# A change to a kernel

A Trainium2 kernel in Tile for eight cores. Each change is traced through the code before it is run; then its result is given, and at the end why.

## The inputs

From the reference program:

~~~python
kernel_name = 'mk_prb_d1_jaxref_r8_a74348'
~~~

The reference program's inputs, by name, type and shape, before any split over the cores:

~~~text
L0_attn_x: bfloat16 [8, 512, 128]
L0_attn_Wqkv: bfloat16 [384, 128]
L0_attn_bqkv: bfloat16 [384]
L0_attn_Wo: bfloat16 [128, 128]
L0_attn_bo: bfloat16 [128]
L0_ffn_Wqkv: bfloat16 [6, 128, 3072]
L0_ffn_q_scale: bfloat16 [6, 64]
L0_ffn_k_scale: bfloat16 [6, 64]
L0_ffn_Wo: bfloat16 [6, 1024, 128]
L0_ffn_ln_g: bfloat16 [6, 128]
L0_ffn_ln_b: bfloat16 [6, 128]
L0_ffn_W1: bfloat16 [6, 128, 682]
L0_ffn_b1: bfloat16 [6, 682]
L0_ffn_W2: bfloat16 [6, 341, 128]
L0_ffn_b2: bfloat16 [6, 128]
~~~

## The kernel

This version passes the check below.

~~~python
import math
import numpy as np
import concourse.bass as bass
import concourse.tile as tile
from concourse import mybir
BF = mybir.dt.bfloat16
F32 = mybir.dt.float32
A = mybir.AluOpType
AF = mybir.ActivationFunctionType
NPBF = mybir.dt.np(BF)
DEPTH, NH, DH, S, D, NI = 6, 16, 64, 512, 128, 341
MB = [(0, 128), (128, 128), (256, 85)]
HT = 256
def input_shard_spec():
    return {"L0_attn_x": (("core_a", "core_b", "hbm"), None, None)}
def _tables():
    half = np.arange(0, DH, 2, dtype=np.float64)
    inv_freq = 1.0 / 10000.0 ** (half / DH)
    t = np.arange(S, dtype=np.float64)
    fr = t[:, None] * inv_freq[None, :]
    base = (half + 0.4 * DH) / (1.4 * DH)
    sc = base[None, :] ** ((t[:, None] - S // 2) / 16.0)
    cos, sin = np.cos(fr).T, np.sin(fr).T
    sc = sc.T
    tab = np.stack([cos * sc, sin * sc, cos / sc, sin / sc], 0)
    tab = np.concatenate([tab, tab, tab, tab], 1)
    return tab.astype(NPBF)
def _masks():
    p = np.arange(128) % 64
    i = np.arange(32)
    ok = (p[:, None] >= i[None, :]) & (p[:, None] <= i[None, :] + 32)
    m = np.where(ok, 0.0, -1e30).astype(np.float32)
    full = np.broadcast_to(m[:, None, None, None, :], (128, 2, 4, 2, 32)).copy()
    first = full.copy()
    first[0:32, 0, :, 0, :] = -1e30
    return np.stack([full, first], 0).reshape(2, 128, 512).astype(NPBF)
def kernel(tc, ins, outs):
    nc = tc.nc
    out = outs[0]
    PS = bass.MemoryType.PSUM
    tabD = nc.inline_tensor(_tables(), name="rot_tables")
    maskD = nc.inline_tensor(_masks(), name="band_masks")
    identD = nc.inline_tensor(np.eye(128).astype(NPBF), name="ident_bf")
    identFD = nc.inline_tensor(np.eye(128).astype(np.float32), name="ident_f32")
    cenD = nc.inline_tensor((np.eye(128) - 1.0 / 128).astype(NPBF), name="center")
    e4 = np.zeros((128, 32), np.float32)
    for p in range(128):
        e4[p, p // 32::4] = 1.0
    e4D = nc.inline_tensor(e4.astype(NPBF), name="onehot_pair")
    bc = np.zeros((128, 4, 128), np.float32)
    for hg in range(4):
        for p in range(128):
            bc[32 * hg + p // 32, hg, p] = 1.0
    bcD = nc.inline_tensor(bc.astype(NPBF), name="onehot_bcast")
    oh = np.zeros((128, 4, 32), np.float32)
    for pr in range(4):
        oh[0:64, pr, pr::8] = 1.0
        oh[64:128, pr, 4 + pr::8] = 1.0
    ohD = nc.inline_tensor(oh.astype(NPBF), name="onehot_head")
    import contextlib
    st = contextlib.ExitStack()
    with st:
        cst = st.enter_context(tc.tile_pool(name="cst", bufs=1))
        wp = st.enter_context(tc.tile_pool(name="wp", bufs=2))
        kp = st.enter_context(tc.tile_pool(name="kp", bufs=2))
        sb = st.enter_context(tc.tile_pool(name="sb", bufs=2))
        sm = st.enter_context(tc.tile_pool(name="sm", bufs=2))
        gen = st.enter_context(tc.tile_pool(name="gen", bufs=3, space=PS))
        pss = st.enter_context(tc.tile_pool(name="pss", bufs=4, space=PS))
        pnd = st.enter_context(tc.tile_pool(name="pnd", bufs=1, space=PS))
        def act(*a, **k):
            return nc.scalar.activation(*a, **k)
        def after(later, earlier):
            tc.add_manual_dep(later.ins, earlier.ins.name,
                              mybir.DependencyInfo(mybir.DependencyClass.NoSync, mybir.DependencyReason.DATA), reason="order")
        drp = st.enter_context(tc.tile_pool(name="drp", bufs=4, space=bass.MemoryType.DRAM))
        nc.scalar.preload_act_table_set("natural_log_exp_and_others")
        x_tok = cst.tile([128, 4, 128], BF, name="x_tok")
        nc.sync.dma_start(x_tok[:], ins["L0_attn_x"][0].rearrange("(c p) d -> p c d", p=128))
        ident = cst.tile([128, 128], BF, name="ident")
        nc.sync.dma_start(ident[:], identD[:, :])
        identF = cst.tile([128, 128], F32, name="identF")
        nc.sync.dma_start(identF[:], identFD[:, :])
        wqkv, wo, w1, w2 = [], [], [], []
        Wq, Wod, W1d, W2d = ins["L0_ffn_Wqkv"], ins["L0_ffn_Wo"], ins["L0_ffn_W1"], ins["L0_ffn_W2"]
        def load_layer(l):
            t = wp.tile([128, 3072], BF, name="wqkv_", tag="wqkv")
            for half in range(2):
                nc.sync.dma_start(t[:, 1024 * half:1024 * half + 1024].rearrange("p (h j) -> p h j", j=32),
                                  Wq[l][:, 0:2048].rearrange("p (h x j) -> p x h j", x=2, j=32)[:, half])
            nc.sync.dma_start(t[:, 2048:3072], Wq[l][:, 2048:3072])
            wqkv.append(t)
            t = wp.tile([128, 8, 128], BF, name="wo_", tag="wo")
            nc.sync.dma_start(t[:], Wod[l].rearrange("(p r) d -> r p d", r=128))
            wo.append(t)
            t = wp.tile([128, 682], BF, name="w1_", tag="w1")
            nc.sync.dma_start(t[:], W1d[l])
            w1.append(t)
            t = wp.tile([128, 3, 128], BF, name="w2_", tag="w2")
            nc.sync.dma_start(t[:, 0:2, :], W2d[l][0:256].rearrange("(m r) d -> r m d", r=128))
            nc.sync.dma_start(t[0:85, 2, :], W2d[l][256:341])
            w2.append(t)
        load_layer(0)
        tabs = cst.tile([128, 4, S], BF, name="tabs")
        nc.sync.dma_start(tabs[:], tabD[:, :, :].rearrange("k p t -> p k t"))
        vp = cst.tile([6, 13, 128], BF, name="vp")
        nc.vector.memset(vp[:], 0.0)
        qs, ks = ins["L0_ffn_q_scale"], ins["L0_ffn_k_scale"]
        for i, src in ((0, qs), (2, ks)):
            for half in range(2):
                nc.scalar.dma_start(vp[:, i + half, :].rearrange("l (g j) -> l g j", j=32),
                                    src[:, 32 * half:32 * half + 32].unsqueeze(1).to_broadcast([6, 4, 32]))
        nc.scalar.dma_start(vp[:, 4, :], ins["L0_ffn_ln_g"][:, :])
        nc.scalar.dma_start(vp[:, 5, :], ins["L0_ffn_ln_b"][:, :])
        nc.scalar.dma_start(vp[:, 6, :], ins["L0_ffn_b2"][:, :])
        b1 = ins["L0_ffn_b1"]
        for m, (o, n) in enumerate(MB):
            nc.scalar.dma_start(vp[:, 7 + m, 0:n], b1[:, o:o + n])
            nc.scalar.dma_start(vp[:, 10 + m, 0:n], b1[:, NI + o:NI + o + n])
        masks = cst.tile([128, 2, 512], BF, name="masks")
        nc.sync.dma_start(masks[:], maskD[:, :, :].rearrange("k p t -> p k t"))
        e4t = cst.tile([128, 32], BF, name="e4t")
        nc.sync.dma_start(e4t[:], e4D[:, :])
        bct = cst.tile([128, 4, 128], BF, name="bct")
        nc.sync.dma_start(bct[:], bcD[:, :, :])
        oht = cst.tile([128, 4, 32], BF, name="oht")
        nc.sync.dma_start(oht[:], ohD[:, :, :])
        cen = cst.tile([128, 128], BF, name="cen")
        nc.sync.dma_start(cen[:], cenD[:, :])
        o128 = cst.tile([128, 128], BF, name="o128")
        nc.vector.memset(o128[:], 1.0 / 128)
        eps = cst.tile([128, 1], F32, name="eps")
        nc.vector.memset(eps[:], 1e-5)
        nb32 = cst.tile([128, 1], F32, name="nb32")
        nc.vector.memset(nb32[:], -32.0 * math.log(2.0))
        nb64 = cst.tile([128, 1], F32, name="nb64")
        nc.vector.memset(nb64[:], -64.0 * math.log(2.0))
        wm = cst.tile([128, 3, 128], BF, name="wm")
        nc.scalar.dma_start(wm[:], ins["L0_attn_Wqkv"][:, :].rearrange("(k p) d -> p k d", p=128))
        wom = cst.tile([128, 16, 32], BF, name="wom")
        nc.gpsimd.memset(wom[:], 0.0)
        nc.scalar.dma_start(wom[:, :, 0:8], ins["L0_attn_Wo"][:, :].rearrange("o (r e) -> o r e", e=8))
        bqk = cst.tile([128, 2, 16], BF, name="bqk")
        nc.gpsimd.memset(bqk[:], 0.0)
        bm = ins["L0_attn_bqkv"][:].rearrange("(r c) -> c r", c=24)
        for g in range(4):
            for i in range(2):
                with nc.allow_non_contiguous_dma(reason="small bias"):
                    nc.scalar.dma_start(bqk[32 * g:32 * g + 8, i, :], bm[8 * i:8 * i + 8, :])
        bv = cst.tile([128, 4, 8], BF, name="bv")
        bvs = ins["L0_attn_bqkv"][:].rearrange("(b g c) -> g b c", g=4, c=24)
        for g in range(4):
            nc.scalar.dma_start(bv[32 * g:32 * g + 32, :, :], bvs[g:g + 1, :, 16:24].to_broadcast([32, 4, 8]))
        bo = cst.tile([128, 1], BF, name="bo")
        nc.scalar.dma_start(bo[:], ins["L0_attn_bo"][:].unsqueeze(1))
        X = [cst.tile([128, S], F32, name=f"X{i}") for i in range(2)]
        xs = [cst.tile([128, S], BF, name=f"xs{i}") for i in range(2)]
        xnT = cst.tile([128, S], BF, name="xnT")
        for t in xs:
            nc.vector.memset(t[64:128, 0:1], 0.0)
        xf = sb.tile([128, 4, 128], F32, name="xf", tag="rd")
        nc.vector.tensor_copy(xf[:], x_tok[:])
        stt = sm.tile([128, 4, 6], F32, name="stt")
        mv = cst.tile([128, 4, 2], F32, name="mv")
        for c in range(4):
            nc.vector.bn_stats(stt[:, c, :], xf[:, c, :])
            nc.vector.bn_aggr(mv[:, c, :], stt[:, c, :])
        rs = cst.tile([128, 4], F32, name="rs")
        nc.scalar.activation(rs[:], mv[:, :, 1], AF.Ln, bias=eps[:])
        nc.scalar.activation(rs[:], rs[:], AF.Exp, scale=-0.5)
        xn = sb.tile([128, 4, 128], F32, name="xn", tag="rd")
        for c in range(4):
            nc.vector.tensor_scalar(xn[:, c, :], xf[:, c, :], mv[:, c, 0:1], rs[:, c:c + 1], A.subtract, A.mult)
            pt = gen.tile([128, 512], F32, name="pt", tag="gen")
            nc.tensor.transpose(pt[:, 0:128], xn[:, c, :], identF[:])
            nc.vector.tensor_copy(X[0][:, 128 * c:128 * c + 128], pt[:, 0:128])
        def shift_copy(Xt, xst, lo, hi):
            nc.vector.tensor_copy(xst[0:64, lo:hi], Xt[0:64, lo:hi])
            a = max(lo, 1)
            nc.vector.tensor_copy(xst[64:128, a:hi], Xt[64:128, a - 1:hi - 1])
        shift_copy(X[0], xs[0], 0, 256)
        shift_copy(X[0], xs[0], 256, 512)
        nc.vector.tensor_copy(xnT[:], X[0][:])
        pv_ = gen.tile([128, 13, 8], BF, name="pv_", tag="gen")
        for i in range(13):
            nc.tensor.transpose(pv_[:, i, 0:6], vp[:, i, :], ident[0:6, 0:6])
        vec = cst.tile([128, 13, 6], F32, name="vec")
        nc.vector.tensor_copy(vec[:], pv_[:, :, 0:6])
        lnb = cst.tile([128, 6], BF, name="lnb")
        nc.vector.tensor_copy(lnb[:], vec[:, 5, :])
        rt, w1g, b1p = [], [], []
        def prep_layer(l):
            if l > 0:
                load_layer(l)
            t = wp.tile([128, 8, S], BF, name="rt_", tag="rt")
            for k in range(2):
                for half in range(2):
                    nc.vector.tensor_scalar(t[:, 4 * k + half, :], tabs[:, 2 * k, :], vec[:, 2 * k + half, l:l + 1], None, A.mult)
                    nc.vector.tensor_scalar(t[:, 4 * k + 2 + half, :], tabs[:, 2 * k + 1, :], vec[:, 2 * k + half, l:l + 1],
                                            -1.0 if half else 1.0, A.mult, A.mult)
            rt.append(t)
            t = wp.tile([128, 682], BF, name="w1g_", tag="w1g")
            nc.vector.tensor_scalar(t[:], w1[l][:], vec[:, 4, l:l + 1], None, A.mult)
            w1g.append(t)
            pb = gen.tile([128, 6], F32, name="pb", tag="gen")
            for m, (o, n) in enumerate(MB):
                nc.tensor.matmul(pb[0:n, m:m + 1], lhsT=w1[l][:, o:o + n], rhs=lnb[:, l:l + 1], start=True, stop=True)
                nc.tensor.matmul(pb[0:n, 3 + m:4 + m], lhsT=w1[l][:, NI + o:NI + o + n], rhs=lnb[:, l:l + 1], start=True, stop=True)
            t = wp.tile([128, 6], F32, name="b1p_", tag="b1p")
            for m, (o, n) in enumerate(MB):
                nc.vector.tensor_tensor(t[0:n, m:6:3], pb[0:n, m:6:3], vec[0:n, 7 + m:13:3, l], A.add)
            b1p.append(t)
        K = [kp.tile([128, 2, 4, 32 + S], BF, name="K", tag="K") for i in range(2)]
        for t in K:
            nc.gpsimd.memset(t[:, :, :, 0:32], 0.0)
        vnat_prev = {}
        def half_stream(hf):
            lo = HT * hf
            for l in range(DEPTH):
                W = wqkv[l]
                xsl = xs[0]
                Kt = K[l % 2]
                raws = []
                n2 = gen.tile([128, 2, HT], F32, name="n2", tag="gen")
                for kind in range(2):
                    raw = sb.tile([128, 2, 4, HT], BF, name="raw", tag="raw", bufs=3)
                    for j in range(2):
                        for half in range(2):
                            ps = gen.tile([128, 2, HT], F32, name="psqk", tag="gen")
                            for i in range(2):
                                col = 1024 * half + 512 * kind + 128 * (2 * j + i)
                                nc.tensor.matmul(ps[:, i, :], lhsT=W[:, col:col + 128], rhs=xsl[:, lo:lo + HT], start=True, stop=True)
                            act(raw[:, half, 2 * j:2 * j + 2, :], ps[:], AF.Copy)
                        sq = sb.tile([128, 2, 2, HT], BF, name="sq", tag="sq", bufs=2)
                        nc.vector.tensor_tensor(sq[:], raw[:, :, 2 * j:2 * j + 2, :], raw[:, :, 2 * j:2 * j + 2, :], A.mult)
                        for half in range(2):
                            for i in range(2):
                                hg = 2 * j + i
                                nc.tensor.matmul(n2[32 * hg:32 * hg + 32, kind, :], lhsT=e4t[:], rhs=sq[:, half, i, :],
                                                 start=(half == 0), stop=(half == 1), tile_position=(0, 32 * hg), skip_group_check=True)
                    raws.append(raw)
                    yield
                n2s = sm.tile([128, 2, HT], F32, name="n2s")
                nc.vector.tensor_scalar(n2s[:], n2[:], 1e-24, None, A.max)
                act(n2s[:], n2s[:], AF.Ln)
                rc = sm.tile([128, 2, HT], BF, name="rc")
                act(rc[:], n2s[:], AF.Exp, scale=-0.5)
                rbs = []
                for kind in range(2):
                    rb = sb.tile([128, 4, HT], BF, name="rb", tag="rb", bufs=3)
                    for j in range(2):
                        pb_ = gen.tile([128, 2, HT], F32, name="pb_", tag="gen")
                        for i in range(2):
                            nc.tensor.matmul(pb_[:, i, :], lhsT=bct[:, 2 * j + i, :], rhs=rc[:, kind, :], start=True, stop=True)
                        act(rb[:, 2 * j:2 * j + 2, :], pb_[:], AF.Copy)
                    rbs.append(rb)
                def table(k):
                    return rt[l][:, k:k + 2, lo:lo + HT].unsqueeze(2).to_broadcast([128, 2, 4, HT])
                def norm(kind):
                    return rbs[kind][:].unsqueeze(1).to_broadcast([128, 2, 4, HT])
                Ks = Kt[:, :, :, 32 + lo:32 + lo + HT]
                m2 = sb.tile([128, 2, 4, HT], BF, name="m2", tag="m2", bufs=1)
                nc.vector.tensor_tensor(Ks, raws[1][:], table(4), A.mult)
                nc.vector.tensor_tensor(m2[:], raws[1][:], table(6), A.mult)
                for half in range(2):
                    nc.vector.tensor_tensor(Ks[:, half], Ks[:, half], m2[:, 1 - half], A.add)
                yield
                vns, vss = [], []
                for cc in range(HT // 128):
                    c = lo // 128 + cc
                    vn = sb.tile([128, 1024], BF, name="vn", tag="vn", bufs=4)
                    for j in range(2):
                        pv = gen.tile([128, 512], F32, name="psv", tag="gen")
                        nc.tensor.matmul(pv[:], lhsT=xsl[:, 128 * c:128 * c + 128],
                                         rhs=W[:, 2048 + 512 * j:2560 + 512 * j], start=True, stop=True)
                        act(vn[:, 512 * j:512 * j + 512], pv[:], AF.Copy)
                    vs = sb.tile([128, 1024], BF, name="vs", tag="vs", bufs=3)
                    nc.sync.dma_start(vs[32:128, :], vn[0:96, :])
                    if c == 0:
                        nc.gpsimd.memset(vs[0:32, :], 0.0)
                    else:
                        nc.sync.dma_start(vs[0:32, :], vnat_prev[(l, c - 1)][96:128, :])
                    vnat_prev[(l, c)] = vn
                    vns.append(vn)
                    vss.append(vs)
                nc.vector.tensor_tensor(raws[0][:], raws[0][:], norm(0), A.mult)
                qa = sb.tile([128, 2, 4, HT], BF, name="qa", tag="qa", bufs=2)
                qb = sb.tile([128, 2, 4, HT], BF, name="qb", tag="qb", bufs=2)
                nc.vector.tensor_tensor(Ks, Ks, norm(1), A.mult)
                nc.vector.tensor_tensor(qa[:], raws[0][:], table(0), A.mult)
                nc.vector.tensor_tensor(qb[:], raws[0][:], table(2), A.mult)
                yield
                att = sb.tile([128, 8, HT], BF, name="att", tag="att", bufs=2)
                pT = sb.tile([128, 4, 2, 4, 2, 32], BF, name="pT", tag="pT", bufs=2)
                sss = []
                for g in range(4):
                    ss = pss.tile([128, 2, 4, 2, 32], F32, name="ss", tag="ss")
                    nc.tensor.matmul(ss[:].rearrange("p c a b t -> p (c a b t)"), lhsT=ident[:],
                                     rhs=masks[:, 1 if lo == 0 else 0, :], start=True, stop=False, skip_group_check=True)
                    sss.append(ss)
                for cc in range(2):
                    for hg in range(4):
                        for par in range(2):
                            for half, qt, qh in ((0, qa, 0), (1, qa, 1), (0, qb, 1), (1, qb, 0)):
                                for rg in range(2):
                                    for g in range(4):
                                        k0 = lo + 128 * cc + 32 * par + 64 * rg
                                        q0 = 128 * cc + 64 * rg + 32 * par
                                        nc.tensor.matmul(sss[g][64 * rg:64 * rg + 64, cc, hg, par, :],
                                                         lhsT=Kt[32 * g:32 * g + 32, half, hg, k0:k0 + 64],
                                                         rhs=qt[32 * g:32 * g + 32, qh, hg, q0:q0 + 32],
                                                         start=False, stop=(qt is qb and half == 1), tile_position=(32 * g, 64 * rg), skip_group_check=True)
                dn = gen.tile([128, 2, 64], F32, name="dn", tag="gen")
                for g in range(4):
                    act(pT[:, g], sss[g][:], AF.Exp, scale=8.0)
                for hg in range(4):
                    for g in range(4):
                        cg = 64 * (g % 2) + 32 * (g // 2)
                        nc.tensor.matmul(dn[cg:cg + 32], lhsT=oht[:, hg, :], rhs=pT[:, g, :, hg].rearrange("p c b t -> p c (b t)"),
                                         start=(hg == 0), stop=(hg == 3), tile_position=(0, cg), skip_group_check=True)
                dl = sm.tile([128, 2, 64], F32, name="dl")
                act(dl[:], dn[:], AF.Ln, scale=2.0 ** -32)
                dx = sm.tile([128, 2, 64], BF, name="dx")
                act(dx[:], dl[:], AF.Exp, scale=-1.0, bias=nb32[:])
                dd = drp.tile([128, 128], BF, name="dd")
                nc.sync.dma_start(dd[:, :], dx[:].rearrange("p c t -> p (c t)"))
                rd = sb.tile([128, 2, 2, 4, 2, 64], BF, name="rd", tag="rd", bufs=2)
                for hh in range(2):
                    src = dd[64 * hh:64 * hh + 64, :].rearrange("(o q x) t -> o q (x t)", o=1, q=2)[:, :, 0:1024]
                    nc.sync.dma_start(rd[64 * hh:64 * hh + 64].rearrange("p q r a c t -> p q (r a c t)"), src.to_broadcast([64, 2, 1024]))
                yield
                for cc in range(HT // 128):
                    pos = [pss.tile([128, 8, 64], F32, name="po", tag="ss") for _ in range(2)]
                    for pair in range(8):
                        for par in range(2):
                            vt = vns[cc] if par else vss[cc]
                            for rg in range(2):
                                for hh in range(2):
                                    nc.tensor.matmul(pos[rg][64 * hh:64 * hh + 64, pair, 32 * par:32 * par + 32],
                                                     lhsT=vt[64 * rg:64 * rg + 64, 128 * pair + 64 * hh:128 * pair + 64 * hh + 64],
                                                     rhs=pT[64 * rg:64 * rg + 64, 2 * (pair % 2) + hh, cc, pair // 2, par, :],
                                                     start=True, stop=True, tile_position=(64 * rg, 64 * hh), skip_group_check=True)
                    for rg in range(2):
                        nc.vector.tensor_tensor(att[:, :, 128 * cc + 64 * rg:128 * cc + 64 * rg + 64].rearrange("p (a q) t -> p q a t", q=2),
                                                pos[rg][:].rearrange("p (a q) t -> p q a t", q=2), rd[:, :, rg, :, cc], A.mult)
                yield
                pw = gen.tile([128, HT], F32, name="pw", tag="gen")
                for pair in range(8):
                    nc.tensor.matmul(pw[:], lhsT=wo[l][:, pair, :], rhs=att[:, pair, :], start=(pair == 0), stop=(pair == 7))
                Xa, Xb = X[0], X[1]
                nc.vector.tensor_tensor(Xb[:, lo:lo + HT], pw[:], Xa[:, lo:lo + HT], A.add)
                xf_ = xs[1]
                shift_copy(Xb, xf_, lo, lo + HT)
                pl = gen.tile([128, 2, HT], F32, name="pl", tag="gen")
                nc.tensor.matmul(pl[:, 0, :], lhsT=cen[:], rhs=xf_[:, lo:lo + HT], start=True, stop=True)
                sq2 = sm.tile([128, HT], BF, name="sq2")
                act(sq2[:], pl[:, 0, :], AF.Square)
                nc.tensor.matmul(pl[:, 1, :], lhsT=o128[:], rhs=sq2[:], start=True, stop=True)
                lv = sm.tile([128, HT], F32, name="lv")
                act(lv[:], pl[:, 1, :], AF.Ln, bias=eps[:])
                rv = sm.tile([128, HT], F32, name="rv")
                act(rv[:], lv[:], AF.Exp, scale=-0.5)
                xh = sm.tile([128, HT], BF, name="xh")
                nc.vector.tensor_tensor(xh[:], pl[:, 0, :], rv[:], A.mult)
                yield
                hT = sb.tile([128, 3, HT], BF, name="hT", tag="hT", bufs=2)
                for m, (o, n) in enumerate(MB):
                    ph = gen.tile([128, 2, HT], F32, name="ph", tag="gen")
                    nc.tensor.matmul(ph[0:n, 1, :], lhsT=w1g[l][:, NI + o:NI + o + n], rhs=xh[:], start=True, stop=True)
                    nc.tensor.matmul(ph[0:n, 0, :], lhsT=w1g[l][:, o:o + n], rhs=xh[:], start=True, stop=True)
                    gl = sm.tile([128, HT], BF, name="gl", bufs=3)
                    gi_ = act(gl[0:n, :], ph[0:n, 1, :], AF.Gelu, bias=b1p[l][0:n, 3 + m:4 + m])
                    nc.vector.scalar_tensor_tensor(hT[0:n, m, :], ph[0:n, 0, :], b1p[l][0:n, m:m + 1], gl[0:n, :], A.add, A.mult)
                pre = nc.scalar.preload_act_table_set("natural_log_exp_and_others")
                after(pre, gi_)
                p2 = gen.tile([128, HT], F32, name="p2", tag="gen")
                for m, (o, n) in enumerate(MB):
                    nc.tensor.matmul(p2[:], lhsT=w2[l][0:n, m, :], rhs=hT[0:n, m, :], start=(m == 0), stop=(m == 2))
                nc.vector.scalar_tensor_tensor(Xa[:, lo:lo + HT], p2[:], vec[:, 6, l:l + 1], Xb[:, lo:lo + HT], A.add, A.add)
                if l < DEPTH - 1:
                    shift_copy(Xa, xs[0], lo, lo + HT)
                yield
        attnT = cst.tile([128, S], F32, name="attnT")
        def main_attn():
            wT = cst.tile([128, 16, 24], BF, name="wT")
            for k in range(3):
                pt = gen.tile([128, 128], BF, name="ptb", tag="gen")
                nc.tensor.transpose(pt[:], wm[:, k, :], ident[:])
                nc.vector.tensor_copy(wT[:].rearrange("p r c -> p (r c)")[:, 128 * k:128 * k + 128], pt[:])
            wqp = cst.tile([128, 2, 16, 32], BF, name="wqp")
            nc.gpsimd.memset(wqp[:], 0.0)
            for i in range(2):
                nc.vector.tensor_copy(wqp[:, i, :, 0:8], wT[:, :, 8 * i:8 * i + 8])
            xv = xnT[:].rearrange("p (a g t) -> p g a t", g=4, t=32)
            qk = [cst.tile([128, 4, 16, 32], BF, name=f"qkm{i}") for i in range(2)]
            for i in range(2):
                for r8 in range(4):
                    ps = pss.tile([128, 4, 128], F32, name="pmq", tag="ss")
                    for r in range(4):
                        for g in range(4):
                            nc.tensor.matmul(ps[32 * g:32 * g + 32, r, :], lhsT=wqp[:, i, 4 * r8 + r, :], rhs=xv[:, g],
                                             start=True, stop=True, tile_position=(0, 32 * g), skip_group_check=True)
                    nc.vector.tensor_tensor(qk[i][:, :, 4 * r8:4 * r8 + 4, :].rearrange("p a r t -> p r a t"),
                                            ps[:].rearrange("p r (a t) -> p r a t", t=32),
                                            bqk[:, i, 4 * r8:4 * r8 + 4].unsqueeze(2).unsqueeze(3).to_broadcast([128, 4, 4, 32]), A.add)
            vm = cst.tile([128, 16, 4, 32], BF, name="vm")
            nc.gpsimd.memset(vm[:], 0.0)
            ps = pss.tile([128, 16, 4, 8], F32, name="pmv", tag="ss")
            for h in range(16):
                for rho in range(4):
                    nc.tensor.matmul(ps[32 * rho:32 * rho + 32, h], lhsT=xnT[:, 32 * h:32 * h + 32],
                                     rhs=wT[:, rho:16:4, 16:24], start=True, stop=True, tile_position=(0, 32 * rho), skip_group_check=True)
            nc.vector.tensor_tensor(vm[:, :, :, 0:8], ps[:], bv[:].unsqueeze(1).to_broadcast([128, 16, 4, 8]), A.add)
            ones32 = cst.tile([128, 32], BF, name="ones32")
            nc.vector.memset(ones32[:], 1.0)
            woT = cst.tile([128, 16, 128], BF, name="woT")
            for r4 in range(4):
                pt = pss.tile([128, 4, 128], F32, name="pmw", tag="ss")
                for r in range(4):
                    for g in range(4):
                        nc.tensor.matmul(pt[32 * g:32 * g + 32, r, :], lhsT=wom[:, 4 * r4 + r, :], rhs=ident[:],
                                         start=True, stop=True, tile_position=(0, 32 * g), skip_group_check=True)
                nc.vector.tensor_copy(woT[:, 4 * r4:4 * r4 + 4, :], pt[:])
            bof = cst.tile([128, 1], F32, name="bof")
            nc.vector.tensor_copy(bof[:], bo[:])
            vals = cst.tile([128, 4, 16, 32], BF, name="vals")
            yield
            vflat = vals[:].rearrange("p a r t -> p a (r t)")
            for a in range(4):
                for qh in range(2):
                    nd = pnd.tile([128, 2, 256], F32, name="nd", tag="nd")
                    for g in range(4):
                        h = 4 * a + g
                        qv = qk[0][32 * g:32 * g + 32, a, 8 * qh:8 * qh + 8, :].rearrange("p r t -> p (r t)")
                        for b2 in range(2):
                            s_ = pss.tile([128, 2, 256], F32, name="pms", tag="ss")
                            for j in range(2):
                                b = 2 * b2 + j
                                nc.tensor.matmul(s_[:, j, :], lhsT=qk[1][32 * g:32 * g + 32, a, 4 * b:4 * b + 4, :].rearrange("p r t -> p (r t)"),
                                                 rhs=qv, start=True, stop=True, tile_position=(32 * g, 0))
                            pe = sb.tile([128, 2, 256], BF, name="pe", tag="pe", bufs=3)
                            act(pe[:], s_[:], AF.Exp, scale=1.0 / math.sqrt(8.0))
                            for j in range(2):
                                b = 2 * b2 + j
                                nc.tensor.matmul(nd[32 * g:32 * g + 32, 0, :], lhsT=vm[:, h, b, :], rhs=pe[:, j, :], start=(b == 0), stop=False,
                                                 tile_position=(0, 32 * g), skip_group_check=True)
                                nc.tensor.matmul(nd[32 * g:32 * g + 32, 1, :], lhsT=ones32[:], rhs=pe[:, j, :], start=False, stop=(b == 3),
                                                 tile_position=(0, 32 * g), skip_group_check=True)
                            yield
                    l_ = sm.tile([128, 256], F32, name="l_", bufs=1)
                    act(l_[:], nd[:, 1, :], AF.Ln, scale=2.0 ** -64)
                    act(l_[:], l_[:], AF.Exp, scale=-1.0, bias=nb64[:])
                    nc.vector.tensor_tensor(vflat[:, a, 256 * qh:256 * qh + 256], nd[:, 0, :], l_[:], A.mult)
            for g in range(4):
                pg = pnd.tile([128, 4, 32], F32, name="pg", tag="nd")
                for r in range(16):
                    nc.tensor.matmul(pg[:], lhsT=woT[32 * g:32 * g + 32, r, :], rhs=vals[32 * g:32 * g + 32, :, r, :],
                                     start=(r == 0), stop=(r == 15), tile_position=(32 * g, 0))
                nc.vector.tensor_scalar(attnT[:].rearrange("p (a g t) -> p g a t", g=4, t=32)[:, g], pg[:], bof[:], None, A.add)
        NSTEP = 8
        prep_layer(0)
        sa, sb_, sm_ = half_stream(0), half_stream(1), main_attn()
        LAG = 4
        if True:
            for i in range(NSTEP * DEPTH + LAG):
                if i % NSTEP == NSTEP // 2 and i // NSTEP + 1 < DEPTH:
                    prep_layer(i // NSTEP + 1)
                next(sa, None)
                if i >= LAG:
                    next(sb_, None)
                if i >= 3:
                    next(sm_, None)
            for s_ in (sa, sb_, sm_):
                for _ in s_:
                    pass
        mine = cst.tile([128, 4, 128], BF, name="mine")
        nc.vector.tensor_tensor(attnT[:], attnT[:], X[0][:], A.add)
        for c in range(4):
            pt = gen.tile([128, 128], F32, name="ptf", tag="gen")
            nc.tensor.transpose(pt[:], attnT[:, 128 * c:128 * c + 128], identF[:])
            nc.vector.tensor_tensor(mine[:, c, :], pt[:], x_tok[:, c, :], A.add)
        every = kp.tile([128, 8, 512], BF, name="every", tag="K")
        with tc.collective(replica_groups=[list(range(8))], shared_outs=[every[:]], sems=1) as cc:
            (recv,) = cc.sems
            cc.remote_dma_broadcast_einops(every[:], mine[:].rearrange("p c d -> p (c d)"), remote_sem=recv, repeat="R p f -> S p R f")
            cc.wait_inc(recv, 16, acquire=[every[:]])
        nc.sync.dma_start(out.rearrange("b (c p) d -> p b c d", p=128), every[:].rearrange("p b (c d) -> p b c d", c=4))
~~~

## The check

Each version is built for the chip and then run in the instruction-level simulator with its race detector on. The run must end, and the outputs must be finite and agree with the reference within bounds. A version can fail by a data race, a semaphore race, a deadlock, NaN or inf, wrong values, a read of memory that it has not written, or a refusal by the build. The simulator fills memory that was never written with NaN and refuses most reads of bytes that still belong to an earlier tile. Tile gives a tile its slot at its first write; tiles of one tag take their slots in the order in which the code first writes them, while other ready work may be reordered; a deadlock over slots is found when the kernel is built.

## Change 1, to the kernel above

~~~diff
--- before.py
+++ after.py
@@ -26,13 +26,13 @@
     tab = np.concatenate([tab, tab, tab, tab], 1)
     return tab.astype(NPBF)
 def _masks():
-    p = np.arange(128) % 64
-    i = np.arange(32)
-    ok = (p[:, None] >= i[None, :]) & (p[:, None] <= i[None, :] + 32)
-    m = np.where(ok, 0.0, -1e30).astype(np.float32)
-    full = np.broadcast_to(m[:, None, None, None, :], (128, 2, 4, 2, 32)).copy()
-    first = full.copy()
-    first[0:32, 0, :, 0, :] = -1e30
+    p = np.arange(128)[:, None]
+    i = np.arange(64)[None, :]
+    m0 = np.where((p >= i) & (p <= i + 32), 0.0, -1e30)
+    m1 = np.where((p >= i + 32) & (p <= i + 64), 0.0, -1e30)
+    mf = np.where(p >= 32, m0, -1e30)
+    full = np.broadcast_to(np.stack([m0, m1], 1)[:, None], (128, 4, 2, 64))
+    first = np.broadcast_to(np.stack([mf, m1], 1)[:, None], (128, 4, 2, 64))
     return np.stack([full, first], 0).reshape(2, 128, 512).astype(NPBF)
 def kernel(tc, ins, outs):
     nc = tc.nc
@@ -53,9 +53,8 @@
             bc[32 * hg + p // 32, hg, p] = 1.0
     bcD = nc.inline_tensor(bc.astype(NPBF), name="onehot_bcast")
     oh = np.zeros((128, 4, 32), np.float32)
-    for pr in range(4):
-        oh[0:64, pr, pr::8] = 1.0
-        oh[64:128, pr, 4 + pr::8] = 1.0
+    for hg in range(4):
+        oh[:, hg, hg::4] = 1.0
     ohD = nc.inline_tensor(oh.astype(NPBF), name="onehot_head")
     import contextlib
     st = contextlib.ExitStack()
@@ -259,7 +258,7 @@
                 def norm(kind):
                     return rbs[kind][:].unsqueeze(1).to_broadcast([128, 2, 4, HT])
                 Ks = Kt[:, :, :, 32 + lo:32 + lo + HT]
-                m2 = sb.tile([128, 2, 4, HT], BF, name="m2", tag="m2", bufs=1)
+                m2 = sb.tile([128, 2, 4, HT], BF, name="m2", tag="m2", bufs=2)
                 nc.vector.tensor_tensor(Ks, raws[1][:], table(4), A.mult)
                 nc.vector.tensor_tensor(m2[:], raws[1][:], table(6), A.mult)
                 for half in range(2):
@@ -283,66 +282,69 @@
                     vnat_prev[(l, c)] = vn
                     vns.append(vn)
                     vss.append(vs)
-                nc.vector.tensor_tensor(raws[0][:], raws[0][:], norm(0), A.mult)
+                nc.vector.tensor_tensor(Ks, Ks, norm(1), A.mult)
                 qa = sb.tile([128, 2, 4, HT], BF, name="qa", tag="qa", bufs=2)
-                qb = sb.tile([128, 2, 4, HT], BF, name="qb", tag="qb", bufs=2)
-                nc.vector.tensor_tensor(Ks, Ks, norm(1), A.mult)
+                m2 = sb.tile([128, 2, 4, HT], BF, name="m2", tag="m2", bufs=2)
                 nc.vector.tensor_tensor(qa[:], raws[0][:], table(0), A.mult)
-                nc.vector.tensor_tensor(qb[:], raws[0][:], table(2), A.mult)
+                nc.vector.tensor_tensor(m2[:], raws[0][:], table(2), A.mult)
+                for half in range(2):
+                    nc.vector.tensor_tensor(qa[:, half], qa[:, half], m2[:, 1 - half], A.add)
+                nc.vector.tensor_tensor(qa[:], qa[:], norm(0), A.mult)
                 yield
                 att = sb.tile([128, 8, HT], BF, name="att", tag="att", bufs=2)
-                pT = sb.tile([128, 4, 2, 4, 2, 32], BF, name="pT", tag="pT", bufs=2)
-                sss = []
-                for g in range(4):
-                    ss = pss.tile([128, 2, 4, 2, 32], F32, name="ss", tag="ss")
-                    nc.tensor.matmul(ss[:].rearrange("p c a b t -> p (c a b t)"), lhsT=ident[:],
-                                     rhs=masks[:, 1 if lo == 0 else 0, :], start=True, stop=False, skip_group_check=True)
-                    sss.append(ss)
+                pT = sb.tile([128, 2, 4, 4, 2, 64], BF, name="pT", tag="pT", bufs=2)
+                dn = gen.tile([128, HT], F32, name="dn", tag="gen")
                 for cc in range(2):
+                    c = lo // 128 + cc
+                    sss = []
+                    for g in range(4):
+                        ss = pss.tile([128, 4, 2, 64], F32, name="ss", tag="ss")
+                        nc.tensor.matmul(ss[:].rearrange("p a b t -> p (a b t)"), lhsT=ident[:],
+                                         rhs=masks[:, 1 if c == 0 else 0, :], start=True, stop=False, skip_group_check=True)
+                        sss.append(ss)
                     for hg in range(4):
-                        for par in range(2):
-                            for half, qt, qh in ((0, qa, 0), (1, qa, 1), (0, qb, 1), (1, qb, 0)):
-                                for rg in range(2):
-                                    for g in range(4):
-                                        k0 = lo + 128 * cc + 32 * par + 64 * rg
-                                        q0 = 128 * cc + 64 * rg + 32 * par
-                                        nc.tensor.matmul(sss[g][64 * rg:64 * rg + 64, cc, hg, par, :],
-                                                         lhsT=Kt[32 * g:32 * g + 32, half, hg, k0:k0 + 64],
-                                                         rhs=qt[32 * g:32 * g + 32, qh, hg, q0:q0 + 32],
-                                                         start=False, stop=(qt is qb and half == 1), tile_position=(32 * g, 64 * rg), skip_group_check=True)
-                dn = gen.tile([128, 2, 64], F32, name="dn", tag="gen")
-                for g in range(4):
-                    act(pT[:, g], sss[g][:], AF.Exp, scale=8.0)
-                for hg in range(4):
+                        for j in range(2):
+                            k0 = 128 * c + 32 * j
+                            q0 = 128 * cc + 64 * j
+                            for half in range(2):
+                                for g in range(4):
+                                    nc.tensor.matmul(sss[g][:, hg, j, :], lhsT=Kt[32 * g:32 * g + 32, half, hg, k0:k0 + 128],
+                                                     rhs=qa[32 * g:32 * g + 32, half, hg, q0:q0 + 64],
+                                                     start=False, stop=(half == 1), tile_position=(32 * g, 0), skip_group_check=True)
                     for g in range(4):
-                        cg = 64 * (g % 2) + 32 * (g // 2)
-                        nc.tensor.matmul(dn[cg:cg + 32], lhsT=oht[:, hg, :], rhs=pT[:, g, :, hg].rearrange("p c b t -> p c (b t)"),
-                                         start=(hg == 0), stop=(hg == 3), tile_position=(0, cg), skip_group_check=True)
-                dl = sm.tile([128, 2, 64], F32, name="dl")
+                        act(pT[:, cc, g], sss[g][:], AF.Exp, scale=8.0)
+                    for hg in range(4):
+                        for g in range(4):
+                            cg = 64 * (g % 2) + 32 * (g // 2)
+                            nc.tensor.matmul(dn[cg:cg + 32, 128 * cc:128 * cc + 128], lhsT=oht[:, hg, :], rhs=pT[:, cc, g, hg].rearrange("p j t -> p (j t)"),
+                                             start=(hg == 0), stop=(hg == 3), tile_position=(0, cg), skip_group_check=True)
+                    yield
+                dl = sm.tile([128, HT], F32, name="dl")
                 act(dl[:], dn[:], AF.Ln, scale=2.0 ** -32)
-                dx = sm.tile([128, 2, 64], BF, name="dx")
+                dx = sm.tile([128, HT], BF, name="dx")
                 act(dx[:], dl[:], AF.Exp, scale=-1.0, bias=nb32[:])
-                dd = drp.tile([128, 128], BF, name="dd")
-                nc.sync.dma_start(dd[:, :], dx[:].rearrange("p c t -> p (c t)"))
-                rd = sb.tile([128, 2, 2, 4, 2, 64], BF, name="rd", tag="rd", bufs=2)
+                dd = drp.tile([128, HT], BF, name="dd")
+                nc.sync.dma_start(dd[:, :], dx[:])
+                rd = sb.tile([128, 2, 4, HT], BF, name="rd", tag="rd", bufs=2)
                 for hh in range(2):
-                    src = dd[64 * hh:64 * hh + 64, :].rearrange("(o q x) t -> o q (x t)", o=1, q=2)[:, :, 0:1024]
-                    nc.sync.dma_start(rd[64 * hh:64 * hh + 64].rearrange("p q r a c t -> p q (r a c t)"), src.to_broadcast([64, 2, 1024]))
+                    src = dd[64 * hh:64 * hh + 64, :].rearrange("(o q x) t -> o q (x t)", o=1, q=2)[:, :, 0:4 * HT]
+                    nc.sync.dma_start(rd[64 * hh:64 * hh + 64].rearrange("p q a t -> p q (a t)"), src.to_broadcast([64, 2, 4 * HT]))
                 yield
                 for cc in range(HT // 128):
-                    pos = [pss.tile([128, 8, 64], F32, name="po", tag="ss") for _ in range(2)]
-                    for pair in range(8):
-                        for par in range(2):
-                            vt = vns[cc] if par else vss[cc]
-                            for rg in range(2):
+                    for j in range(2):
+                        po = pss.tile([128, 4, 2, 64], F32, name="po", tag="ss")
+                        vt = vns[cc] if j else vss[cc]
+                        for hg in range(4):
+                            for q in range(2):
                                 for hh in range(2):
-                                    nc.tensor.matmul(pos[rg][64 * hh:64 * hh + 64, pair, 32 * par:32 * par + 32],
-                                                     lhsT=vt[64 * rg:64 * rg + 64, 128 * pair + 64 * hh:128 * pair + 64 * hh + 64],
-                                                     rhs=pT[64 * rg:64 * rg + 64, 2 * (pair % 2) + hh, cc, pair // 2, par, :],
-                                                     start=True, stop=True, tile_position=(64 * rg, 64 * hh), skip_group_check=True)
-                    for rg in range(2):
-                        nc.vector.tensor_tensor(att[:, :, 128 * cc + 64 * rg:128 * cc + 64 * rg + 64].rearrange("p (a q) t -> p q a t", q=2),
-                                                pos[rg][:].rearrange("p (a q) t -> p q a t", q=2), rd[:, :, rg, :, cc], A.mult)
+                                    pair = 2 * hg + q
+                                    nc.tensor.matmul(po[64 * hh:64 * hh + 64, hg, q, :],
+                                                     lhsT=vt[:, 128 * pair + 64 * hh:128 * pair + 64 * hh + 64],
+                                                     rhs=pT[:, cc, 2 * q + hh, hg, j, :],
+                                                     start=True, stop=True, tile_position=(0, 64 * hh), skip_group_check=True)
+                        t0 = 128 * cc + 64 * j
+                        nc.vector.tensor_tensor(att[:, :, t0:t0 + 64].rearrange("p (a q) t -> p q a t", q=2),
+                                                po[:].rearrange("p a q t -> p q a t"), rd[:, :, :, t0:t0 + 64], A.mult)
                 yield
                 pw = gen.tile([128, HT], F32, name="pw", tag="gen")
                 for pair in range(8):
@@ -457,7 +459,7 @@
                     nc.tensor.matmul(pg[:], lhsT=woT[32 * g:32 * g + 32, r, :], rhs=vals[32 * g:32 * g + 32, :, r, :],
                                      start=(r == 0), stop=(r == 15), tile_position=(32 * g, 0))
                 nc.vector.tensor_scalar(attnT[:].rearrange("p (a g t) -> p g a t", g=4, t=32)[:, g], pg[:], bof[:], None, A.add)
-        NSTEP = 8
+        NSTEP = 9
         prep_layer(0)
         sa, sb_, sm_ = half_stream(0), half_stream(1), main_attn()
         LAG = 4
~~~

### Trace

1. The hunks in order.
- `_masks` now yields per chunk a [128,4,2,64] table (hg, j, t), still reshaped to 512 columns.
- `oh` becomes one-hot in `hg::4` for all rows.
- First `m2` site: `bufs=1` becomes 2.
- Attention core: `qb` goes and a second `m2` is used. `pT` becomes [128,2,4,4,2,64] and `dn` [128,HT]. Four `ss` banks (tag "ss") per cc, with a `yield` in the cc loop. `dl`, `dx`, `dd`, `rd` are reshaped and `po` is one bank per (cc, j).
- `NSTEP` goes from 8 to 9.

2. Mask and key window. `Kt` column k holds token k-32. For `k0 = 128 * c + 32 * j`, partition p is token 128c-32+32j+p, and query i is 128c+64j+i. The band q-32..q gives i<=p<=i+32 for j=0 and i+32<=p<=i+64 for j=1. Those are m0 and m1. The largest column is 384+32+128=544=32+S. Stream a at c=1, j=1 ends at 288, the end of its own half. At c=0, `mf` drops p<32. Shapes (128,2,64), then (128,1,2,64), broadcast to (128,4,2,64); 4*2*64=512. Closed.

3. Does the query rotation keep its value? The removed code summed K0·qa0, K1·qa1, K0·qb1 and K1·qb0. Now qa0+qb1 meets K0 and qa1+qb0 meets K1, through `qa[:, half], m2[:, 1 - half]`. `norm(0)` does not depend on half, so applying it last is equal up to rounding. Both m2 halves are written before they are read.

4. PSUM for the scores. `ss` is 512 fp32, one bank. The mask matmul with `start=True` clears and sets all four quadrants, then scores with `start=False` add. Only row tile 32g writes bank g after the full-array mask, whose row groups overlap it. Row tiles of different g use different banks, as the Trainium skill's PSUM page asks when it warns that different row tiles must not write one bank at once.

5. `dn`: cg takes 0, 64, 32, 96, one quadrant per g. At cc=1, hg=0 `start` clears bits over columns 0:128 too, but not the data, and that group is finished. Row x sums head group x%4, so rows 0..3 of each quadrant are hg 0..3. `dd` is [128,256]; the slice `0:4 * HT` takes those rows; row 64hh+32q is g=2q+hh. `rd[64hh:].. "p q a t -> p q (a t)"` is [64,2,1024], equal to the source. Closed.

6. Values. `vs` partition p is token 128c-32+p and `vn` is 128c+p, matching j=0 and j=1. Pair 2*hg+q with hh is head 4hg+2q+hh, matching `pT[:, cc, 2 * q + hh, hg, j, :]`. `po` fills one bank, each matmul standing alone, with column tiles 0 and 64. The multiply has shapes [128,2,4,64] on all three operands and one PSUM input. Legal.

7. Step count. Yields per layer are 2 (kinds), 1 (K), 1 (q), 2 (cc), 1 (rd), 1 (att), 1 (xh), 1 (end), which is 10, while `NSTEP = 9`. The passing code had 8 and 8. Does `prep_layer` then come too early? It is traced at i=4, 13, 22, 31, 40 for layers 1..5. At i=13 stream b has run steps 0..8 and still owes step 9 of layer 0, which reads `w1g[0]`, `w2[0]`, `b1p[0]`. Layer 2 reuses those slots, so its writes wait for work later in the code. `pb` needs only `w1[2]`, whose slot is free, so it is written and keeps one of three "gen" slots until `b1p[2]` can be written.

8. Can that become a cycle? The worst case is i=40: b has finished layer 3 through cc1, so its `dn` is held, and `pb[5]` is held until b's step 9 at i=43. Stream a's step 0 passes `psqk`, `psqk`, then `n2` takes the third slot. The next `psqk` needs one back. `dn` returns it, since its reader `act(dl[:], dn[:], ...)` needs no gen slot and is ready work. At i=41 `psqk` rolls through one slot; at i=42 `n2` is read out and `pw`, `pl` follow; at i=43 `ph` and `p2` run, freeing `b1p[3]`. At i=31, `n2` and `pb[4]` leave one slot, also enough. No cycle. The 58 iterations leave two steps of a, drained afterwards before b.

9. Other tags. Four `ss` are taken and read out inside one step. `vs` with 3 slots: b's second waits for a's att, which does not depend on b. `raw`, `rb`, `qa` and `pT` turn over by step 3 or 7 of each stream. `K`, `X` and `xs` are rewritten only after b's lagged reads in the code. Nothing blocks.

10. SBUF growth per partition: `qb` -8192, `m2` +4096, `pT` from 4096 to 8192 over two buffers +8192, `dl` +1024, `dx` +512. Net +5632. Is there room? In bytes, padded to 32.
- cst: 22752 through `lnb` (tabs 4096, vp 3328, masks 2048, X 4096, xs 2048 among them), then attnT 2048, wT 768, wqp 2048, qkm 8192, vm 4096, ones32 64, woT 4096, bof 32, vals 4096, mine 1024: 49216.
- wp: 2*(6144+2048+1376+768+8192+1376+32)=39872.
- kp: 2*8704=17408.
- sb: rd 8192, raw 12288, sq 4096, rb 6144, m2 8192, vn 8192, vs 6144, qa 8192, att 8192, pT 16384, hT 3072, pe 3072: 92160.
- sm: 192+4096+2048+2048+1024+1024+2048+2048+1024+1536+1024=18112.

11. The sum is 216768. The Trainium skill's SBUF page gives 224 KiB active less 16 KiB of descriptor scratch, about 208 KiB usable, which is 212992. The old total is 211136, 1856 under; the new one is 3776 over. All these pools stay open together in `st`, so no slot is handed from one pool to another. The exact reserve of the builder is not in the printed lines.

12. Weighing. Arithmetic, layout and slot order hold. The mismatched `NSTEP` only delays loads. The space total exceeds the stated limit, and that would be met at build on every schedule. The forecast is a refusal for lack of SBUF space, with the remaining doubt on the exact usable size; a slot deadlock around step 8 is a distant second.

Verdict before the run: the build refuses it (chance of passing: 30 in 100).

### Result

The version was refused by the build.

~~~text
ValueError: Not enough space for pool "sm" with 17.6875 kb per partition, max_allocated=0 in MemoryType.SB. There was 13.84375 kb per partition left
Pool allocated at kernel.py:78
~~~

## Trying a fix

Steps 10 and 11 found this. The message's 17.6875 kb for "sm" is 18112 bytes against 14176 left, 3936 short. The second "m2" buffer costs 4096. Both "m2" declarations must return to one slot, because each tile is consumed shortly after its write.

~~~diff
--- before.py
+++ after.py
@@ -259,5 +259,5 @@
                     return rbs[kind][:].unsqueeze(1).to_broadcast([128, 2, 4, HT])
                 Ks = Kt[:, :, :, 32 + lo:32 + lo + HT]
-                m2 = sb.tile([128, 2, 4, HT], BF, name="m2", tag="m2", bufs=2)
+                m2 = sb.tile([128, 2, 4, HT], BF, name="m2", tag="m2", bufs=1)
                 nc.vector.tensor_tensor(Ks, raws[1][:], table(4), A.mult)
                 nc.vector.tensor_tensor(m2[:], raws[1][:], table(6), A.mult)
@@ -285,5 +285,5 @@
                 nc.vector.tensor_tensor(Ks, Ks, norm(1), A.mult)
                 qa = sb.tile([128, 2, 4, HT], BF, name="qa", tag="qa", bufs=2)
-                m2 = sb.tile([128, 2, 4, HT], BF, name="m2", tag="m2", bufs=2)
+                m2 = sb.tile([128, 2, 4, HT], BF, name="m2", tag="m2", bufs=1)
                 nc.vector.tensor_tensor(qa[:], raws[0][:], table(0), A.mult)
                 nc.vector.tensor_tensor(m2[:], raws[0][:], table(2), A.mult)
~~~

The "sb" pool shrinks by 4096 bytes, which leaves 18272 for the 18112 of "sm", 160 to spare, and no later pool lies in SBUF. One "m2" slot cannot close a cycle: `Ks` or `qa` has its slot before each "m2" write, and two adds free it. The remaining risk is a fault hidden by the refusal, chiefly `NSTEP = 9` against ten yields with `pb` holding a "gen" slot; by count two slots suffice there. Chance of passing: 84 in 100.

The patched version passed the check.

The run confirms that one "m2" slot makes the pools fit and that no slot deadlock hid behind the refusal; it was not run on a chip. The patch cures the fault for the check and gives up the change's double buffering of "m2". "Both "m2" declarations must return to one slot" is too strong: any 3936 bytes freed would do. One slot for `pT`, worth 8192, is another place, untried.

## Why change 1 failed

The deciding rule, that the SBUF pools held open together must fit one partition in sum, comes from the message: "sm" is the last of them opened, so it meets the shortage. Before the change the total of 211136 bytes fitted. It held the 8192 bytes of `qb`, but `pT` had half its new size, "m2" had a single slot, and `dl` and `dx` were smaller; the change adds 5632 bytes net.

On a chip. The build refuses this version, so no program exists and nothing reaches a chip.

The trace in hindsight. The forecast was right. Steps 10 and 11 decided it, by adding every pool.

Step 11 counts its margins, "3776 over" and "1856 under", from the page's approximate 208 KiB, and says that the builder's exact reserve was not printed. With the totals of step 10, the message implies that the usable space was 212832 bytes, 160 below 208 KiB, so against the builder's own limit the margins are 3936 over and 1696 under. Step 12's "only delays loads" has the direction wrong: with ten yields, `NSTEP = 9` traces `prep_layer` earlier in the streams from layer 2 on, and only the writes that reuse a slot still being read wait, as step 7 says.

The result settles the doubt about usable size. The slot-deadlock doubt of steps 7 and 8 is answered by the patched version, which keeps the ten yields and `NSTEP = 9`.

To carry over. When a change adds or enlarges a tile, or raises `bufs`, in a kernel whose pools nearly fill SBUF, add every open pool in padded bytes and treat the page's "≈208 KiB" as an upper estimate.
